# A change to a kernel

A Trainium2 kernel in raw Bass. Each change is traced through the code before it is run; then its result is given, and at the end why.

## The inputs

From the reference program:

~~~python
kernel_name = 'mk_prb_d2_jaxref_r8_fe89d1'
~~~

The reference program's inputs, by name, type and shape:

~~~text
L0_attn_x: float32 [32, 256, 128]
L0_attn_Wq: float32 [128, 128]
L0_attn_bq: float32 [128]
L0_attn_Wk: float32 [128, 128]
L0_attn_bk: float32 [128]
L0_attn_Wv: float32 [128, 128]
L0_attn_bv: float32 [128]
L0_attn_Wo: float32 [128, 128]
L0_attn_bo: float32 [128]
L0_attn_slopes: float32 [16]
L0_ffn_gate_w: float32 [128, 8]
L0_ffn_base_wgu: float32 [128, 704]
L0_ffn_base_wd: float32 [352, 128]
L0_ffn_exp_wgu: float32 [8, 128, 704]
L0_ffn_exp_wd: float32 [8, 352, 128]
L1_attn_Wq: float32 [128, 128]
L1_attn_bq: float32 [128]
L1_attn_Wk: float32 [128, 128]
L1_attn_bk: float32 [128]
L1_attn_Wv: float32 [128, 128]
L1_attn_bv: float32 [128]
L1_attn_Wo: float32 [128, 128]
L1_attn_bo: float32 [128]
L1_ffn_CB: float32 [128, 128]
L1_ffn_SCB: float32 [128]
L1_ffn_bias: float32 [128]
~~~

## The kernel

This version passes the check below.

~~~python
import numpy as np
from contextlib import ExitStack
import concourse.bass as bass
from concourse import mybir
BATCHES, SEQ, HID = 32, 256, 128
HEADS = 16
HEAD_DIM = HID // HEADS
INTER = 352
EXPERTS = 8
MLPS = EXPERTS + 1
QT = SEQ // 128
FT = -(-INTER // 128)
F_ROWS = [min(128, INTER - 128 * f) for f in range(FT)]
UNITS = MLPS * FT
TURNS = BATCHES - 1
EPS = 1e-5
DEPTH = 3
X_SCALE = 16.0
W_SCALE = 64.0
A_SCALE = 16.0
QK_SCALE = 32.0
SIGMA = QK_SCALE * QK_SCALE
GU_SCALE = X_SCALE * W_SCALE
Y_SCALE = A_SCALE * W_SCALE
STRIP = 64
PARTS = 8
MAX_ROW = PARTS * (HEAD_DIM - 1) + 3
FIELDS = (128, 128, EXPERTS, EXPERTS, HEADS, 3, 6)
HANDOVER = 15
def unit_of(w):
    u = (w - HANDOVER) % UNITS
    return u // FT, u % FT
ATTENTION = {
    0: ([], [("pv", 1, 3)], [("stats", 0, 0)]),
    1: ([("aggr", 0, 0), ("norm_ctx", 1, 3)], [("ctx_n", 1, 3), ("norm", 0, 0)], [("strips2", 1, 0)]),
    2: ([("max", 1, 0)], [("ctxT", 1, 0)], [("xn", 0, 0), ("exp", 0, 0)]),
    3: ([("max", 1, 1)], [("out", 1, 0)], [("exp", 0, 1)]),
    4: ([], [("pv", 0, 0)], [("hold", 1, 0), ("xT", 0, 0)]),
    5: ([("max", 1, 2)], [("exp", 0, 2)], [("norm_ctx", 0, 0)]),
    6: ([("ctx_n", 0, 0), ("max", 1, 3)], [("exp", 0, 3)], [("qk", 0, 0)]),
    7: ([], [("pv", 0, 1)], [("split_qk", 0, 0), ("v", 1, 0)]),
    8: ([("max", 1, 4)], [("exp", 0, 4)], [("norm_ctx", 0, 1), ("strips", 0, 0)]),
    9: ([("ctx_n", 0, 1), ("max", 1, 5)], [("exp", 0, 5)], [("router", 0, 0)]),
    10: ([("route", 0, 0)], [("pv", 0, 2), ("route", 0, 1)], [("split_x", 0, 0), ("route", 0, 2)]),
    11: ([("max", 1, 6), ("route", 0, 3)], [("exp", 0, 6), ("e2", 0, 0)], [("norm_ctx", 0, 2)]),
    12: ([("ctx_n", 0, 2), ("max", 1, 7), ("route", 0, 4)], [("exp", 0, 7), ("route", 0, 5)], [("route", 0, 6)]),
    13: ([("maxT", 1, 0)], [("pv", 0, 3), ("route", 0, 7)], [("strips2", 0, 0), ("route", 0, 8)]),
    14: ([("norm_ctx", 0, 3)], [("ctx_n", 0, 3)], []),
    15: ([("max", 0, 0)], [("ctxT", 0, 0)], [("exp", 1, 0)]),
    16: ([("max", 0, 1)], [("exp", 1, 1)], [("v", 0, 0), ("keep_x", 0, 0)]),
    17: ([], [("pv", 1, 0)], []),
    18: ([("max", 0, 2)], [("exp", 1, 2)], [("norm_ctx", 1, 0)]),
    19: ([("ctx_n", 1, 0), ("max", 0, 3)], [("out", 0, 0)], [("exp", 1, 3), ("start", 0, 0), ("load", 0, 0), ("stats", 1, 0)]),
    20: ([("aggr", 1, 0)], [("pv", 1, 1), ("norm", 1, 0)], [("xn", 1, 0)]),
    21: ([("max", 0, 4)], [("exp", 1, 4)], [("norm_ctx", 1, 1), ("ctx_n", 1, 1), ("xT", 1, 0)]),
    22: ([("max", 0, 5)], [("exp", 1, 5)], [("qk", 1, 0)]),
    23: ([], [("pv", 1, 2)], [("split_qk", 1, 0)]),
    24: ([("max", 0, 6)], [("exp", 1, 6)], [("norm_ctx", 1, 2), ("strips", 1, 0)]),
    25: ([("ctx_n", 1, 2), ("max", 0, 7)], [("exp", 1, 7)], [("dense", 1, 0)]),
    26: ([], [], [("maxT", 0, 0)]),
}
def order_of_stages():
    s = []
    for w in range(UNITS):
        before = [(w - k) % UNITS for k in range(4)]
        early, middle, late = ATTENTION[w]
        if unit_of(before[3])[1] == FT - 1:
            s.append(("y_read", 0, before[3]))
        up, gate = ("up", 0, w), ("gate_u", 0, before[1])
        s += [up, gate] if w else [gate, up]
        s += [("tanh", 0, w)] + early + [("gate_g", 0, w), ("high", 0, before[1]), ("low", 0, before[1])]
        s += middle + [("down", 0, before[2])] + late
    return s
STAGES = order_of_stages()
PIPE = ("up", "high", "tanh", "gate_g", "gate_u", "low", "down", "y_read")
def ahead_of_turns():
    keep, window = [], 0
    for s in STAGES:
        kind, l, n = s
        if kind in ("up",):
            window = n
        if kind in PIPE:
            u = (n - HANDOVER) % UNITS
            if n >= HANDOVER and window >= HANDOVER:
                keep.append(s)
        elif kind == "max" and l == 0:
            keep.append(s)
        elif l == 0 and kind in ("maxT", "stats", "aggr", "norm", "xn", "xT", "qk", "split_qk", "router", "route", "e2",
                                 "strips", "strips2", "v", "start", "load", "split_x", "keep_x"):
            keep.append(s)
    return keep
def with_weights(program):
    s, held, used = [], [], (UNITS - HANDOVER) // FT
    for stage in program:
        kind, _, n = stage
        if stage == ("xT", 0, 0):
            s += [("weights", 0, 0), ("slopes", 0, 0), ("slopes", 1, 0)]
        if kind == "up" and unit_of(n)[1] == 0:
            s.append(("weights", 0, unit_of(n)[0] + 1))
        if kind == "max":
            held.append(stage)
            s += [held.pop(0)] if len(held) > 2 else []
        else:
            s += held if kind == "maxT" else []
            s.append(stage)
    return s + [("weights", 0, m) for m in range(used + 1, MLPS)]
AHEAD = ahead_of_turns()
FIRST = with_weights(AHEAD)
FINAL = [s for s in STAGES if s not in AHEAD]
LAST = [s for s in STAGES if s[1] == 1 and s[0] in ("max", "exp", "pv", "norm_ctx", "ctx_n", "ctxT", "out", "hold", "v", "maxT", "strips2")]
END = [("pv", 1, 3), ("norm_ctx", 1, 3), ("ctx_n", 1, 3), ("ctxT", 1, 0), ("out", 1, 0)]
PROGRAMS = {"first": FIRST, "turn": STAGES, "final": FINAL, "last": LAST, "end": END}
MISC = ("xT", "qk", "v", "router", "maxT", "pv", "norm_ctx", "ctxT", "out", "dense")
RANK = {name: {s: n for n, s in enumerate(p)} for name, p in PROGRAMS.items()}
LINKS = {"stats": 1, "aggr": 1, "route": 1, "norm_ctx": 1, "split_x": 1}
class Signal:
    def __init__(self, sem, signals):
        self.sem, self.signals = sem, signals
        self.done, total = {}, {}
        for name, program in PROGRAMS.items():
            count, self.done[name] = 0, {}
            for s in program:
                count += signals(s)
                self.done[name][s] = count
            total[name] = count
        self.per = total["turn"]
        self.prime = self.per - total["first"]
        self.base, self.total = {"first": self.prime}, self.per * (TURNS + 1)
        for name in ("final", "last", "end"):
            self.base[name] = self.total
            self.total += total[name]
    def before(self, turn, here):
        return self.at(turn, here, here, self.signals(here))
    def at(self, turn, here, stage, short=0):
        name = turn if isinstance(turn, str) else "turn"
        rank = RANK[name]
        this = stage in rank and rank[stage] <= rank[here]
        if isinstance(turn, str):
            return self.base[name] + (self.done[name][stage] - short if this else 0)
        return (turn + (1 if this else 0)) * self.per + (self.done[name][stage] - short)
def of(*kinds, layer=None, number=1):
    return lambda s: number if s[0] in kinds and layer in (None, s[1]) else 0
def build(nc, x, w_mlp, w_sq, fields, b_row, k_rows, out):
    f32, f16, u32 = mybir.dt.float32, mybir.dt.float16, mybir.dt.uint32
    ALU, ACT, AX = mybir.AluOpType, mybir.ActivationFunctionType, mybir.AxisListType
    with ExitStack() as ctx:
        def sb(name, shape, dt=f32):
            return ctx.enter_context(nc.sbuf_tensor(name, shape, dt))
        def sem(name):
            return ctx.enter_context(nc.semaphore(name))
        w32 = sb("w32", [128, MLPS, 2 * INTER + FT * 128])
        wgu = sb("wgu", [128, 2, MLPS, 2, INTER], f16)
        wd = sb("wd", [128, 2, MLPS, FT, 128], f16)
        wsq = sb("wsq", [128, 8, 128])
        small = sb("small", [128, sum(FIELDS)])
        starts = [sum(FIELDS[:n]) for n in range(len(FIELDS))]
        ident, cbs, gates, iota, slope_cols, part_mask, bcol = (small[:, s:s + n] for s, n in zip(starts, FIELDS))
        slope32 = slope_cols.rearrange("p (l h) -> p l h", l=2)
        bcols = sb("bcols", [128, 4])
        brow = sb("brow", [128, 4, 128])
        bv_cols = sb("bv_cols", [128, 2, 128])
        slope_rest, slope_row = sb("slope_rest", [128, 2, HEADS // 2]), sb("slope_row", [128, 2, HEADS // 2])
        slope_part = sb("slope_part", [128, 3, 2, HEADS // 2], f16)
        x_in = sb("x_in", [128, QT, HID])
        acc = sb("acc", [128, QT, HID])
        x_mid = sb("x_mid", [128, QT, HID])
        res1 = sb("res1", [128, QT, HID])
        res_hold = sb("res_hold", [128, QT, HID])
        y_out = sb("y_out", [128, QT, HID])
        x16 = [sb("x16_late", [128, 2, SEQ], f16), sb("x16_early", [128, 2, SEQ], f16)]
        both = lambda name, shape, dt=f32: [sb(f"{name}{l}", shape, dt) for l in (0, 1)]
        stats, mv, rstd = both("stats", [128, QT, 6]), both("mv", [128, QT, 2]), both("rstd", [128, QT])
        var = both("var", [128, QT])
        minus_half = sb("minus_half", [128, QT])
        xn, xs = both("xn", [128, QT, HID]), both("xs", [128, SEQ])
        qk32, qk16 = both("qk32", [128, 2, SEQ]), both("qk16", [128, 2, 2, SEQ], f16)
        strips1, strips2 = both("strips1_", [128, 2, HEADS // 2, SEQ], f16), both("strips2_", [128, 2, HEADS // 2, SEQ], f16)
        V = both("V", [128, QT, HEADS, 32])
        row_max, max_t = both("row_max", [128, QT, HEADS]), both("max_t", [HEADS, SEQ], f16)
        ctx_n, ctx_t = both("ctx_n", [128, QT, HID]), both("ctx_t", [128, SEQ])
        prob = sb("prob", [128, 2, QT, 2, 2, SEQ])
        pv_sb = sb("pv_sb", [128, 2, SEQ])
        rden = sb("rden", [128, 2, QT, 4])
        tanh_sb, gated = sb("tanh_sb", [128, FT, SEQ]), sb("gated", [128, FT, SEQ])
        a32 = sb("a32", [128, DEPTH, SEQ])
        a16 = sb("a16", [128, DEPTH, 2, SEQ], f16)
        y_sb = sb("y_sb", [128, QT, HID])
        logit = sb("logit", [128, QT, EXPERTS])
        top = sb("top", [128, QT, 8])
        topi = sb("topi", [128, QT, 8], u32)
        topf = sb("topf", [128, QT, 2])
        gap, e2, den = sb("gap", [128, QT]), sb("e2", [128, QT]), sb("den", [128, QT])
        w12 = sb("w12", [128, QT, 2])
        pick = sb("pick", [128, 2, QT, EXPERTS])
        cw_next = sb("cw_next", [128, QT, EXPERTS])
        cw = sb("cw", [128, QT, EXPERTS])
        ps_max = ctx.enter_context(nc.psum_tensor("ps_max", [128, 2, 2, SEQ], f32))
        ps_exp = ctx.enter_context(nc.psum_tensor("ps_exp", [128, 2, 2, SEQ], f32))
        ps_gu = [ctx.enter_context(nc.psum_tensor(f"ps_gu{n}", [128, 2, SEQ], f32)) for n in (0, 1)]
        ps_y = ctx.enter_context(nc.psum_tensor("ps_y", [128, 512], f32))
        ps_misc = ctx.enter_context(nc.psum_tensor("ps_misc", [128, 512], f32))
        scratch = [nc.dram_tensor(f"scratch{l}", [2, 2, 128, SEQ], f16, kind="Internal").ap() for l in (0, 1)]
        consts_in, x_first, cleared, rows_in = sem("consts_in"), sem("x_first"), sem("cleared"), sem("rows_in")
        weights_in = [sem(f"weights_in{m}") for m in range(MLPS)]
        slopes_ready, slopes_spread = sem("slopes_ready"), sem("slopes_spread")
        bv_spread, bv_out, biases_ready = sem("bv_spread"), sem("bv_out"), sem("biases_ready")
        weights_high, weights_split = sem("weights_high"), sem("weights_split")
        by_stage = []
        def signal(name, *kinds, layer=None, number=1):
            by_stage.append(Signal(sem(name), of(*kinds, layer=layer, number=number)))
            return by_stage[-1]
        misc_full = signal("misc_full", *MISC)
        misc_out = signal("misc_out", "ctx_n", *(k for k in MISC if k != "norm_ctx"))
        max_full = signal("max_full", "max", number=2)
        max_used = signal("max_used", "max", number=2)
        exp_full = signal("exp_full", "exp")
        exp_used = signal("exp_used", "exp")
        gu_full = signal("gu_full", "up")
        tanh_done = signal("tanh_done", "tanh")
        gated_done = signal("gated_done", "gate_g")
        a_done = signal("a_done", "gate_u")
        hi_done = signal("hi_done", "high")
        lo_done = signal("lo_done", "low")
        y_full = Signal(sem("y_full"), lambda s: int(s[0] == "down" and unit_of(s[2])[1] == FT - 1))
        by_stage.append(y_full)
        y_read = signal("y_read", "y_read")
        y_added = signal("y_added", "y_read")
        acc_set = signal("acc_set", "start")
        cw_set = signal("cw_set", "start")
        x_loaded = signal("x_loaded", "load", number=16)
        var_done = signal("var_done", "norm")
        rstd_done = signal("rstd_done", "norm")
        res_set = signal("res_set", "norm", layer=1)
        held = signal("held", "hold")
        normed = signal("normed", "xn")
        x_split = signal("x_split", "split_x")
        x_kept = signal("x_kept", "keep_x")
        qk_high = signal("qk_high", "split_qk")
        qk_low = signal("qk_low", "split_qk")
        qk_written = signal("qk_written", "split_qk", number=16)
        qk_read = [signal(f"qk_read{l}", "strips", layer=l, number=96) for l in (0, 1)]
        copied = [signal(f"copied{l}", "strips2", layer=l, number=16) for l in (0, 1)]
        max_read = [signal(f"max_read{l}", "maxT", layer=l, number=32) for l in (0, 1)]
        gap_ready = Signal(sem("gap_ready"), lambda s: int(s == ("route", 0, 1)))
        by_stage.append(gap_ready)
        e2_ready = signal("e2_ready", "e2")
        stored = signal("stored", "out", layer=1, number=16)
        dve_link = Signal(sem("dve_link"), lambda s: LINKS.get(s[0], 0))
        by_stage.append(dve_link)
        CONSTS = 16 * 3
        def run(engine, stage):
            for s in FIRST:
                stage(*s, "first")
            engine.wait_ge(weights_split, MLPS)
            for g in by_stage:
                engine.wait_ge(g.sem, g.per)
            with engine.Fori(0, TURNS) as i:
                for s in STAGES:
                    stage(*s, i)
            for name in ("final", "last", "end"):
                for g in by_stage:
                    engine.wait_ge(g.sem, g.base[name])
                for s in PROGRAMS[name]:
                    stage(*s, name)
        block = ctx.enter_context(nc.Block())
        @block.sync
        def _(sp):
            for g in by_stage:
                if g.prime:
                    sp.sem_inc(g.sem, g.prime)
            sp.dma_start(small[:, :], fields).then_inc(consts_in, 16)
            sp.dma_start(x_in[:, :, :], x[0]).then_inc(x_first, 16)
            sp.dma_start(brow[:, :, :], b_row).then_inc(consts_in, 16)
            sp.dma_start(wsq[:, :, :], w_sq).then_inc(consts_in, 16)
            for m in (0, 1):
                sp.dma_start(w32[:, m, :], w_mlp[:, m, :]).then_inc(weights_in[m], 16)
            for l in (0, 1):
                for strips in (strips1[l], strips2[l]):
                    sp.dma_start(strips[:, 1, :, :], k_rows).then_inc(rows_in, 16)
            for m in range(2, MLPS):
                sp.dma_start(w32[:, m, :], w_mlp[:, m, :]).then_inc(weights_in[m], 16)
            def number(value):
                return value if isinstance(value, int) else sp.to_reg(value)
            def wait_first(signal, turn, here, stage):
                value = signal.at(turn, here, stage)
                if not isinstance(value, int):
                    value = sp.to_reg(value)
                    sp.wait_ge(cleared, 1)
                sp.wait_ge(signal.sem, value)
            def stage(kind, l, n, turn):
                here = (kind, l, n)
                if kind == "load":
                    wait_first(acc_set, turn, here, ("start", 0, 0))
                    batch = 1 if isinstance(turn, str) else turn + 2
                    sp.dma_start(x_in[:, :, :], x[batch]).then_inc(x_loaded.sem, 16)
                elif kind == "split_qk":
                    sp.wait_ge(qk_low.sem, qk_low.at(turn, here, here))
                    sp.dma_start(scratch[l].rearrange("a s p t -> p a s t"), qk16[l][:, :, :, :]).then_inc(qk_written.sem, 16)
                elif kind == "strips":
                    through = number(max_full.at(turn, here, ("max", l, 7)))
                    written, kept = number(qk_written.at(turn, here, ("split_qk", l, 0))), number(copied[l].at(turn, here, ("strips2", l, 0)))
                    sp.wait_ge(max_full.sem, through)
                    sp.wait_ge(copied[l].sem, kept)
                    sp.wait_ge(qk_written.sem, written)
                    for side, halves in ((0, (0, 0, 1)), (1, (0, 1, 0))):
                        for r, half in enumerate(halves):
                            sp.dma_start(strips1[l][r:128:PARTS, side, :, :],
                                         scratch[l][half, side].rearrange("(g p) t -> p g t", p=16)).then_inc(qk_read[l].sem, 16)
                elif kind == "strips2":
                    through, there = number(exp_full.at(turn, here, ("exp", l, 7))), number(qk_read[l].at(turn, here, ("strips", l, 0)))
                    sp.wait_ge(exp_full.sem, through)
                    sp.wait_ge(qk_read[l].sem, there)
                    sp.dma_start(strips2[l][:, :, :, :], strips1[l][:, :, :, :]).then_inc(copied[l].sem, 16)
                elif kind == "maxT":
                    there, copy = number(misc_out.at(turn, here, here)), number(copied[l].at(turn, here, ("strips2", l, 0)))
                    sp.wait_ge(misc_out.sem, there)
                    sp.wait_ge(copied[l].sem, copy)
                    for j in (0, 1):
                        row = STRIP * j + MAX_ROW
                        sp.dma_start(strips2[l][row:row + 1, 0, :, :], max_t[l][j:HEADS:2, :]).then_inc(max_read[l].sem, 16)
                elif kind == "out" and l == 1:
                    wait_first(misc_out, turn, here, here)
                    batch = {"final": TURNS, "last": TURNS + 1, "end": TURNS + 2}[turn] if isinstance(turn, str) else turn
                    sp.dma_start(out[batch], y_out[:, :, :]).then_inc(stored.sem, 16)
            run(sp, stage)
            sp.wait_ge(stored.sem, stored.total)
            sp.wait_ge(qk_written.sem, qk_written.total)
        @block.gpsimd
        def _(pool):
            nc.gpsimd.memset(minus_half[:, :], -0.5).then_inc(cleared, 1)
            pool.wait_ge(cleared, 1)
            pool.wait_ge(biases_ready, 1)
            pool.wait_ge(x_first, 16)
            def stage(kind, l, n, turn):
                here = (kind, l, n)
                if kind == "low":
                    rows, b = F_ROWS[unit_of(n)[1]], n % DEPTH
                    pool.wait_ge(hi_done.sem, hi_done.at(turn, here, ("high", 0, n)))
                    nc.gpsimd.tensor_tensor(a16[:rows, b, 1, :], a32[:rows, b, :], a16[:rows, b, 0, :],
                                            ALU.subtract).then_inc(lo_done.sem, 1)
                elif kind == "norm":
                    pool.wait_ge(var_done.sem, var_done.at(turn, here, here))
                    nc.gpsimd.tensor_tensor(rstd[l][:, :], var[l][:, :], minus_half[:, :], ALU.pow).then_inc(rstd_done.sem, 1)
                    if l:
                        pool.wait_ge(held.sem, held.at(turn, here, ("hold", 1, 0)))
                        nc.gpsimd.tensor_tensor(res1[:, :, :], x_mid[:, :, :], brow[:, 1:2, :].to_broadcast([128, QT, HID]), ALU.add).then_inc(res_set.sem, 1)
                elif kind == "split_qk":
                    pool.wait_ge(qk_high.sem, qk_high.at(turn, here, here))
                    nc.gpsimd.tensor_tensor(qk16[l][:, 1], qk32[l][:, :, :], qk16[l][:, 0], ALU.subtract).then_inc(qk_low.sem, 1)
                elif kind == "start":
                    pool.wait_ge(misc_out.sem, misc_out.at(turn, here, ("out", 0, 0)))
                    if not isinstance(turn, str):
                        pool.wait_ge(x_loaded.sem, x_loaded.at(turn, here, ("load", 0, 0)))
                    nc.gpsimd.tensor_tensor(acc[:, :, :], x_in[:, :, :], brow[:, 0:1, :].to_broadcast([128, QT, HID]), ALU.add).then_inc(acc_set.sem, 1)
                elif kind == "y_read":
                    pool.wait_ge(y_read.sem, y_read.at(turn, here, here))
                    pool.wait_ge(acc_set.sem, acc_set.at(turn, here, ("start", 0, 0)))
                    pool.wait_ge(y_added.sem, y_added.before(turn, here))
                    nc.gpsimd.tensor_tensor(acc[:, :, :], acc[:, :, :], y_sb[:, :, :], ALU.add).then_inc(y_added.sem, 1)
            run(pool, stage)
        @block.scalar
        def _(act):
            act.wait_ge(biases_ready, 1)
            def stage(kind, l, n, turn):
                here = (kind, l, n)
                if kind == "high":
                    rows, b = F_ROWS[unit_of(n)[1]], n % DEPTH
                    act.wait_ge(a_done.sem, a_done.at(turn, here, ("gate_u", 0, n)))
                    nc.scalar.activation(a16[:rows, b, 0, :], a32[:rows, b, :], ACT.Copy).then_inc(hi_done.sem, 1)
                elif kind == "weights":
                    act.wait_ge(weights_in[n], 16)
                    nc.scalar.activation(wgu[:, 0, n].rearrange("p s f -> p (s f)"), w32[:, n, 0:2 * INTER], ACT.Copy, scale=W_SCALE)
                    nc.scalar.activation(wd[:, 0, n].rearrange("p f n -> p (f n)"), w32[:, n, 2 * INTER:], ACT.Copy,
                                         scale=W_SCALE).then_inc(weights_high, 1)
                elif kind == "tanh":
                    rows = F_ROWS[unit_of(n)[1]]
                    act.wait_ge(gu_full.sem, gu_full.at(turn, here, ("up", 0, n)))
                    nc.scalar.activation(tanh_sb[:rows, n % FT, :], ps_gu[n % 2][:rows, 0, :], ACT.Tanh,
                                         scale=0.5 / GU_SCALE).then_inc(tanh_done.sem, 1)
                elif kind == "y_read":
                    m = unit_of(n)[0]
                    act.wait_ge(y_full.sem, y_full.at(turn, here, ("down", 0, n)))
                    act.wait_ge(y_added.sem, y_added.before(turn, here))
                    if m:
                        act.wait_ge(cw_set.sem, cw_set.at(turn, here, ("start", 0, 0)))
                    for t in range(QT):
                        by = cw[:, t, m - 1:m] if m else 1.0 / Y_SCALE
                        last = nc.scalar.activation(y_sb[:, t, :], ps_y[:, 128 * t:128 * t + 128], ACT.Copy, scale=by)
                    last.then_inc(y_read.sem, 1)
                elif kind == "exp":
                    act.wait_ge(exp_full.sem, exp_full.at(turn, here, here))
                    nc.scalar.activation(prob[:, n // 2 % 2, n % 2], ps_exp[:, :, :, :], ACT.Exp,
                                         scale=1.0 / SIGMA).then_inc(exp_used.sem, 1)
                elif kind in ("xT", "qk", "v", "maxT", "pv", "ctxT"):
                    act.wait_ge(misc_full.sem, misc_full.at(turn, here, here))
                    if kind == "xT":
                        last = nc.scalar.activation(xs[l][:, :], ps_misc[:, 0:SEQ], ACT.Copy, scale=X_SCALE)
                    elif kind == "qk":
                        nc.scalar.activation(qk32[l][:, 0, :], ps_misc[:, 0:SEQ], ACT.Identity, bias=bcols[:, 2 * l:2 * l + 1],
                                             scale=QK_SCALE / X_SCALE / float(np.sqrt(HEAD_DIM)))
                        last = nc.scalar.activation(qk32[l][:, 1, :], ps_misc[:, SEQ:2 * SEQ], ACT.Identity,
                                                    bias=bcols[:, 2 * l + 1:2 * l + 2], scale=QK_SCALE / X_SCALE)
                    elif kind == "v":
                        last = nc.scalar.activation(V[l][:, :, :, 0:HEAD_DIM],
                                                    ps_misc[:, 0:QT * HID].rearrange("p (t h d) -> p t h d", t=QT, d=HEAD_DIM),
                                                    ACT.Copy, scale=1.0 / X_SCALE)
                    elif kind == "maxT":
                        last = nc.scalar.activation(max_t[l][:, :], ps_misc[0:HEADS, 0:SEQ], ACT.Copy, scale=-1.0 / SIGMA)
                    elif kind == "pv":
                        last = nc.scalar.activation(pv_sb[:, n % 2, :], ps_misc[:, 0:SEQ], ACT.Copy)
                    else:
                        last = nc.scalar.activation(ctx_t[l][:, :], ps_misc[:, 0:SEQ], ACT.Copy)
                    last.then_inc(misc_out.sem, 1)
                elif kind == "e2":
                    act.wait_ge(gap_ready.sem, gap_ready.at(turn, here, ("route", 0, 1)))
                    nc.scalar.activation(e2[:, :], gap[:, :], ACT.Exp).then_inc(e2_ready.sem, 1)
            run(act, stage)
        @block.vector
        def _(dve):
            def number(value):
                return value if isinstance(value, int) else dve.to_reg(value)
            def stage(kind, l, n, turn):
                here = (kind, l, n)
                def linked(stage, plain=False):
                    value = number(dve_link.at(turn, here, stage))
                    if plain:
                        dve.wait_ge(consts_in, CONSTS)
                    dve.wait_ge(dve_link.sem, value)
                if kind == "weights":
                    dve.wait_ge(weights_in[n], 16)
                    dve.wait_ge(weights_high, n + 1)
                    for lo, hi, src in ((wgu[:, 1, n].rearrange("p s f -> p (s f)"), wgu[:, 0, n].rearrange("p s f -> p (s f)"), w32[:, n, 0:2 * INTER]),
                                        (wd[:, 1, n].rearrange("p f n -> p (f n)"), wd[:, 0, n].rearrange("p f n -> p (f n)"), w32[:, n, 2 * INTER:])):
                        last = nc.vector.scalar_tensor_tensor(lo, src, W_SCALE, hi, op0=ALU.mult, op1=ALU.subtract)
                    last.then_inc(weights_split, 1)
                elif kind == "slopes":
                    dve.wait_ge(slopes_ready, 1)
                    for strips in (strips1[l], strips2[l]):
                        last = nc.vector.tensor_copy(strips[:, 0, :, :], slope_row[:, l, :].unsqueeze(2).to_broadcast([128, HEADS // 2, SEQ]))
                    last.then_inc(slopes_spread, 1)
                elif kind == "start":
                    dve.wait_ge(y_read.sem, y_read.at(turn, here, ("y_read", 0, HANDOVER - 1)))
                    linked(("route", 0, 8))
                    nc.vector.tensor_copy(cw[:, :, :], cw_next[:, :, :]).then_inc(cw_set.sem, 1)
                elif kind == "stats":
                    src = x_mid if l else x_in
                    if l:
                        dve.wait_ge(misc_out.sem, misc_out.at(turn, here, ("out", 0, 0)))
                    elif isinstance(turn, str):
                        dve.wait_ge(x_first, 16)
                    else:
                        dve.wait_ge(x_loaded.sem, x_loaded.at(turn, here, ("load", 0, 0)))
                    for t in range(QT):
                        last = nc.vector.bn_stats(stats[l][:, t, :], src[:, t, :])
                    last.then_inc(dve_link.sem, 1)
                elif kind == "aggr":
                    linked(("stats", l, 0), plain=True)
                    for t in range(QT):
                        last = nc.vector.bn_aggr(mv[l][:, t, :], stats[l][:, t, :])
                    last.then_inc(dve_link.sem, 1)
                elif kind == "norm":
                    linked(("aggr", l, 0))
                    nc.vector.tensor_scalar(var[l][:, :], mv[l][:, :, 1], EPS, None, ALU.add).then_inc(var_done.sem, 1)
                elif kind == "xn":
                    src = x_mid if l else x_in
                    dve.wait_ge(rstd_done.sem, rstd_done.at(turn, here, ("norm", l, 0)))
                    for t in range(QT):
                        last = nc.vector.tensor_scalar(xn[l][:, t, :], src[:, t, :], mv[l][:, t, 0:1], rstd[l][:, t:t + 1],
                                                       ALU.subtract, ALU.mult)
                    last.then_inc(normed.sem, 1)
                elif kind == "max":
                    a, t = n // 2, n % 2
                    dst = row_max[l][:, t, 4 * a:4 * a + 4].rearrange("p (g j) -> p j g", j=2)
                    for j in (0, 1):
                        dve.wait_ge(max_full.sem, max_full.at(turn, here, here, 1 - j))
                        nc.vector.tensor_reduce(dst[:, j], ps_max[:, j], axis=AX.X, op=ALU.max).then_inc(max_used.sem, 1)
                elif kind == "gate_g":
                    rows = F_ROWS[unit_of(n)[1]]
                    dve.wait_ge(tanh_done.sem, tanh_done.at(turn, here, ("tanh", 0, n)))
                    nc.vector.scalar_tensor_tensor(gated[:rows, n % FT, :], tanh_sb[:rows, n % FT, :], 1.0,
                                                   ps_gu[n % 2][:rows, 0, :], op0=ALU.add, op1=ALU.mult).then_inc(gated_done.sem, 1)
                elif kind == "gate_u":
                    rows = F_ROWS[unit_of(n)[1]]
                    dve.wait_ge(gated_done.sem, gated_done.at(turn, here, ("gate_g", 0, n)))
                    nc.vector.scalar_tensor_tensor(a32[:rows, n % DEPTH, :], gated[:rows, n % FT, :], 0.5 * A_SCALE / GU_SCALE ** 2,
                                                   ps_gu[n % 2][:rows, 1, :], op0=ALU.mult, op1=ALU.mult).then_inc(a_done.sem, 1)
                elif kind == "split_qk":
                    dve.wait_ge(misc_out.sem, misc_out.at(turn, here, ("qk", l, 0)))
                    nc.vector.tensor_copy(qk16[l][:, 0], qk32[l][:, :, :]).then_inc(qk_high.sem, 1)
                elif kind == "split_x":
                    dve.wait_ge(x_kept.sem, x_kept.at(turn, here, ("keep_x", 0, 0)))
                    dve.wait_ge(gu_full.sem, gu_full.at(turn, here, ("up", 0, UNITS - 1)))
                    dve.wait_ge(misc_out.sem, misc_out.at(turn, here, ("xT", 0, 0)))
                    nc.vector.tensor_copy(x16[0][:, 0, :], xs[0][:, :]).then_inc(dve_link.sem, 1)
                    linked(here)
                    nc.vector.tensor_tensor(x16[0][:, 1, :], xs[0][:, :], x16[0][:, 0, :], ALU.subtract).then_inc(x_split.sem, 1)
                elif kind == "keep_x":
                    dve.wait_ge(gu_full.sem, gu_full.at(turn, here, ("up", 0, HANDOVER - 1)))
                    dve.wait_ge(x_split.sem, x_split.at(turn, here, ("split_x", 0, 0)))
                    nc.vector.tensor_copy(x16[1][:, :, :], x16[0][:, :, :]).then_inc(x_kept.sem, 1)
                elif kind == "router":
                    dve.wait_ge(misc_full.sem, misc_full.at(turn, here, here))
                    nc.vector.tensor_scalar(logit[:, :, :], ps_misc[:, 0:QT * EXPERTS].rearrange("p (t e) -> p t e", t=QT),
                                            1.0 / X_SCALE, None, ALU.mult).then_inc(misc_out.sem, 1)
                elif kind == "route":
                    if n:
                        linked(("route", 0, n - 1))
                    if n == 0:
                        value = number(misc_out.at(turn, here, ("router", 0, 0)))
                        dve.wait_ge(consts_in, CONSTS)
                        dve.wait_ge(misc_out.sem, value)
                        for t in range(QT):
                            last = nc.vector.max(top[:, t, :], logit[:, t, :])
                    elif n == 1:
                        nc.vector.tensor_tensor(gap[:, :], top[:, :, 1], top[:, :, 0], ALU.subtract).then_inc(gap_ready.sem, 1)
                        for t in range(QT):
                            last = nc.vector.max_index(topi[:, t, :], top[:, t, :], logit[:, t, :])
                    elif n == 2:
                        last = nc.vector.tensor_copy(topf[:, :, :], topi[:, :, 0:2])
                    elif n == 3:
                        last = nc.vector.tensor_tensor(pick[:, :, :, :], iota[:, :].unsqueeze(1).unsqueeze(1).to_broadcast([128, 2, QT, EXPERTS]),
                                                       topf[:, :, :].rearrange("p t c -> p c t").unsqueeze(3).to_broadcast([128, 2, QT, EXPERTS]),
                                                       ALU.is_equal)
                    elif n == 4:
                        dve.wait_ge(e2_ready.sem, e2_ready.at(turn, here, ("e2", 0, 0)))
                        last = nc.vector.tensor_scalar(den[:, :], e2[:, :], 1.0, Y_SCALE, ALU.add, ALU.mult)
                    elif n == 5:
                        last = nc.vector.reciprocal(w12[:, :, 0], den[:, :])
                    elif n == 6:
                        last = nc.vector.tensor_tensor(w12[:, :, 1], e2[:, :], w12[:, :, 0], ALU.mult)
                    elif n == 7:
                        last = nc.vector.tensor_tensor(pick[:, :, :, :], pick[:, :, :, :],
                                                       w12[:, :, :].rearrange("p t c -> p c t").unsqueeze(3).to_broadcast([128, 2, QT, EXPERTS]),
                                                       ALU.mult)
                    else:
                        last = nc.vector.tensor_tensor(cw_next[:, :, :], pick[:, 0], pick[:, 1], ALU.add)
                    last.then_inc(dve_link.sem, 1)
                elif kind == "norm_ctx":
                    dve.wait_ge(misc_full.sem, misc_full.at(turn, here, here))
                    src = ps_misc[:, 0:QT * 128].rearrange("p (t h d) -> p t h d", t=QT, d=32)
                    nc.vector.reciprocal(rden[:, n % 2], src[:, :, :, HEAD_DIM]).then_inc(dve_link.sem, 1)
                elif kind == "ctx_n":
                    linked(("norm_ctx", l, n))
                    src = ps_misc[:, 0:QT * 128].rearrange("p (t h d) -> p t h d", t=QT, d=32)
                    dst = ctx_n[l][:, :, 32 * n:32 * n + 32].rearrange("p t (h d) -> p t h d", d=HEAD_DIM)
                    nc.vector.tensor_tensor(dst, src[:, :, :, 0:HEAD_DIM], rden[:, n % 2].unsqueeze(3).to_broadcast([128, QT, 4, HEAD_DIM]),
                                            ALU.mult).then_inc(misc_out.sem, 1)
                elif kind == "hold":
                    dve.wait_ge(misc_out.sem, misc_out.at(turn, here, ("out", 1, 0)))
                    nc.vector.tensor_copy(res_hold[:, :, :], res1[:, :, :]).then_inc(held.sem, 1)
                elif kind in ("out", "dense"):
                    dve.wait_ge(misc_full.sem, misc_full.at(turn, here, here))
                    src = ps_misc[:, 0:QT * HID].rearrange("p (t d) -> p t d", t=QT)
                    if kind == "dense":
                        dve.wait_ge(res_set.sem, res_set.at(turn, here, ("norm", 1, 0)))
                        last = nc.vector.tensor_tensor(res1[:, :, :], src, res1[:, :, :], ALU.add)
                    elif l == 0:
                        dve.wait_ge(y_added.sem, y_added.at(turn, here, ("y_read", 0, HANDOVER - 1)))
                        last = nc.vector.tensor_tensor(x_mid[:, :, :], src, acc[:, :, :], ALU.add)
                    else:
                        dve.wait_ge(held.sem, held.at(turn, here, ("hold", 1, 0)))
                        dve.wait_ge(stored.sem, stored.before(turn, here))
                        last = nc.vector.tensor_tensor(y_out[:, :, :], src, res_hold[:, :, :], ALU.add)
                    last.then_inc(misc_out.sem, 1)
            chain = sem("setup_chain")
            done = [0]
            def then(ins):
                done[0] += 1
                ins.then_inc(chain, 1)
                dve.wait_ge(chain, done[0])
            for tile in (res1[:, :, :], res_hold[:, :, :], ctx_n[1][:, :, :], xs[1][:, :]):
                nc.vector.memset(tile, 0.0)
            nc.vector.memset(prob[:, :, :, :, :, :], 1.0)
            for l in (0, 1):
                last = nc.vector.memset(V[l][:, :, :, :], 0.0)
            then(last)
            for l in (0, 1):
                last = nc.vector.memset(V[l][:, :, :, HEAD_DIM:HEAD_DIM + 1], 1.0)
            dve.wait_ge(consts_in, CONSTS)
            for l in (0, 1):
                last = nc.vector.tensor_copy(bv_cols[:, l, :], bcol[:, 4 + l:5 + l].to_broadcast([128, 128]))
            last.then_inc(bv_spread, 1)
            then(nc.vector.tensor_scalar(slope32[:, :, :], slope32[:, :, :], SIGMA, None, ALU.mult))
            then(nc.vector.tensor_copy(slope_part[:, 0], slope32[:, :, :]))
            then(nc.vector.tensor_tensor(slope_rest[:, :, :], slope32[:, :, :], slope_part[:, 0], ALU.subtract))
            then(nc.vector.tensor_copy(slope_part[:, 1], slope_rest[:, :, :]))
            then(nc.vector.tensor_tensor(slope_part[:, 2], slope_rest[:, :, :], slope_part[:, 1], ALU.subtract))
            then(nc.vector.tensor_scalar(slope_row[:, :, :], slope_part[:, 0], part_mask[:, 0:1], None, ALU.mult))
            for r in (1, 2):
                last = nc.vector.scalar_tensor_tensor(slope_row[:, :, :], slope_part[:, r], part_mask[:, r:r + 1], slope_row[:, :, :],
                                                      op0=ALU.mult, op1=ALU.add)
                if r == 1:
                    then(last)
            last.then_inc(slopes_ready, 1)
            for l in (0, 1):
                nc.vector.tensor_scalar(bcols[:, 2 * l:2 * l + 1], bcol[:, 2 * l:2 * l + 1], QK_SCALE / float(np.sqrt(HEAD_DIM)), None, ALU.mult)
                nc.vector.tensor_scalar(bcols[:, 2 * l + 1:2 * l + 2], bcol[:, 2 * l + 1:2 * l + 2], QK_SCALE, None, ALU.mult)
            then(nc.vector.tensor_tensor(brow[:, 1], brow[:, 1], brow[:, 3], ALU.add))
            then(nc.vector.tensor_scalar(brow[:, 2, :], brow[:, 2, :], 1.0 / 127.0, 1.0 / X_SCALE, ALU.mult, ALU.mult))
            nc.vector.tensor_tensor(cbs[:, :], cbs[:, :], brow[:, 2, :], ALU.mult)
            dve.wait_ge(bv_out, 1)
            for l in (0, 1):
                last = nc.vector.tensor_tensor(brow[:, l, :], ps_misc[:, 128 * l:128 * l + 128], brow[:, l, :], ALU.add)
            last.then_inc(biases_ready, 1)
            run(dve, stage)
        @block.tensor
        def _(pe):
            def stage(kind, l, n, turn):
                here = (kind, l, n)
                if kind == "up":
                    m, f = unit_of(n)
                    rows = F_ROWS[f]
                    before = n - 2 if n >= 2 else UNITS - 1 - n
                    pe.wait_ge(a_done.sem, a_done.at(turn, here, ("gate_u", 0, before)))
                    if isinstance(turn, str) and turn == "first":
                        pe.wait_ge(weights_split, m + 1)
                    if n == HANDOVER:
                        pe.wait_ge(x_split.sem, x_split.at(turn, here, ("split_x", 0, 0)))
                    if n == 0:
                        pe.wait_ge(x_kept.sem, x_kept.at(turn, here, ("keep_x", 0, 0)))
                    for side in (0, 1):
                        cols = slice(128 * f, 128 * f + rows)
                        for k, (w_half, x_half) in enumerate(((0, 0), (0, 1), (1, 0))):
                            last = nc.tensor.matmul(ps_gu[n % 2][:rows, side, :], wgu[:, w_half, m, side, cols], x16[n < HANDOVER][:, x_half, :],
                                                    start=(k == 0), stop=(k == 2))
                    last.then_inc(gu_full.sem, 1)
                elif kind == "down":
                    m, f = unit_of(n)
                    rows = F_ROWS[f]
                    pe.wait_ge(lo_done.sem, lo_done.at(turn, here, ("low", 0, n)))
                    if f == 0:
                        pe.wait_ge(y_read.sem, y_read.at(turn, here, ("y_read", 0, (n - 1) % UNITS)))
                    for t in range(QT):
                        for k, (a_half, w_half) in enumerate(((0, 0), (0, 1), (1, 0))):
                            last = nc.tensor.matmul(ps_y[:, 128 * t:128 * t + 128], a16[:rows, n % DEPTH, a_half, 128 * t:128 * t + 128],
                                                    wd[:rows, w_half, m, f, :], start=(f == 0 and t == 0 and k == 0),
                                                    stop=(f == FT - 1 and k == 2), skip_group_check=True)
                    if f == FT - 1:
                        last.then_inc(y_full.sem, 1)
                elif kind in ("max", "exp"):
                    if kind == "max":
                        full, used, bank, src, one, other, rows = max_full, max_used, ps_max, strips1[l], 0, 1, MAX_ROW
                        if n == 0 and isinstance(turn, str) and turn == "first":
                            pe.wait_ge(slopes_spread, 2)
                        if n == 0:
                            pe.wait_ge(qk_read[l].sem, qk_read[l].at(turn, here, ("strips", l, 0)))
                    else:
                        full, used, bank, src, one, other, rows = exp_full, exp_used, ps_exp, strips2[l], 1, 0, MAX_ROW + 1
                        if n == 0:
                            pe.wait_ge(max_read[l].sem, max_read[l].at(turn, here, ("maxT", l, 0)))
                    a, t = n // 2, n % 2
                    for j in (0, 1):
                        if kind == "max" or j == 0:
                            pe.wait_ge(used.sem, used.before(turn, here) - (kind == "max" and j == 0))
                        for g in (0, 1):
                            strip = slice(STRIP * j, STRIP * j + rows)
                            last = nc.tensor.matmul(bank[:, j, g, :], src[strip, one, 2 * a + g, 128 * t:128 * t + 128],
                                                    src[strip, other, 2 * a + g, :], start=True, stop=True)
                        if kind == "max" or j == 1:
                            last.then_inc(full.sem, 1)
                elif kind in MISC:
                    pe.wait_ge(misc_out.sem, misc_out.before(turn, here))
                    if kind == "xT":
                        pe.wait_ge(normed.sem, normed.at(turn, here, ("xn", l, 0)))
                        for t in range(QT):
                            last = nc.tensor.transpose(ps_misc[:, 128 * t:128 * t + 128], xn[l][:, t, :], ident[:, :])
                    elif kind == "qk":
                        for side in (0, 1):
                            last = nc.tensor.matmul(ps_misc[:, SEQ * side:SEQ * (side + 1)], wsq[:, 4 * l + side, :], xs[l][:, :],
                                                    start=True, stop=True)
                    elif kind in ("v", "dense"):
                        for t in range(QT):
                            last = nc.tensor.matmul(ps_misc[:, 128 * t:128 * t + 128], xs[l][:, 128 * t:128 * t + 128],
                                                    wsq[:, 4 * l + 2, :] if kind == "v" else cbs[:, :], start=True, stop=True)
                    elif kind == "router":
                        for t in range(QT):
                            last = nc.tensor.matmul(ps_misc[:, EXPERTS * t:EXPERTS * (t + 1)], xs[l][:, 128 * t:128 * t + 128], gates[:, :],
                                                    start=True, stop=True)
                    elif kind == "maxT":
                        pe.wait_ge(max_used.sem, max_used.at(turn, here, ("max", l, 7)))
                        for t in range(QT):
                            last = nc.tensor.transpose(ps_misc[0:HEADS, 128 * t:128 * t + 128], row_max[l][:, t, :], ident[:, :])
                    elif kind == "pv":
                        pe.wait_ge(exp_used.sem, exp_used.at(turn, here, ("exp", l, 2 * n + 1)))
                        for t in range(QT):
                            for c in range(4):
                                last = nc.tensor.matmul(ps_misc[32 * c:32 * c + 32, 0:SEQ], V[l][:, t, 4 * n + c, :],
                                                        prob[:, n % 2, t, c % 2, c // 2, :], start=(t == 0), stop=(t == QT - 1))
                    elif kind == "norm_ctx":
                        for t in range(QT):
                            last = nc.tensor.transpose(ps_misc[:, 128 * t:128 * t + 128], pv_sb[:, n % 2, 128 * t:128 * t + 128], ident[:, :])
                    elif kind == "ctxT":
                        for t in range(QT):
                            last = nc.tensor.transpose(ps_misc[:, 128 * t:128 * t + 128], ctx_n[l][:, t, :], ident[:, :])
                    elif kind == "out":
                        for t in range(QT):
                            last = nc.tensor.matmul(ps_misc[:, 128 * t:128 * t + 128], ctx_t[l][:, 128 * t:128 * t + 128],
                                                    wsq[:, 4 * l + 3, :], start=True, stop=True)
                    last.then_inc(misc_full.sem, 1)
            pe.wait_ge(consts_in, CONSTS)
            pe.wait_ge(bv_spread, 1)
            for l in (0, 1):
                last = nc.tensor.matmul(ps_misc[:, 128 * l:128 * l + 128], bv_cols[:, l, :], wsq[:, 4 * l + 3, :], start=True, stop=True)
            last.then_inc(bv_out, 1)
            pe.wait_ge(biases_ready, 1)
            pe.wait_ge(rows_in, 64)
            run(pe, stage)
def kernel(**inputs):
    import concourse.bacc as bacc
    from concourse.bass_utils import run_bass_kernel_spmd
    a = {k: np.asarray(v) for k, v in inputs.items()}
    c = np.ascontiguousarray
    x = a["L0_attn_x"].reshape(BATCHES, QT, 128, HID).transpose(0, 2, 1, 3)
    x = np.concatenate([x, np.zeros((1,) + x.shape[1:], x.dtype)])
    w_gu = np.concatenate([a["L0_ffn_base_wgu"][None], a["L0_ffn_exp_wgu"]]).transpose(1, 0, 2)
    w_d = np.concatenate([a["L0_ffn_base_wd"][None], a["L0_ffn_exp_wd"]])
    w_d = np.pad(w_d, ((0, 0), (0, FT * 128 - INTER), (0, 0))).reshape(MLPS, FT, 128, HID).transpose(2, 0, 1, 3).reshape(128, MLPS, -1)
    w_sq = np.stack([a[f"L{l}_attn_W{n}"].T for l in (0, 1) for n in "qkvo"], 1)
    b_col = np.stack([a["L0_attn_bq"], a["L0_attn_bk"], a["L1_attn_bq"], a["L1_attn_bk"], a["L0_attn_bv"], a["L1_attn_bv"]], 1)
    rows = np.stack([a["L0_attn_bo"], a["L1_attn_bo"], a["L1_ffn_SCB"], a["L1_ffn_bias"]])
    b_row = np.broadcast_to(rows[None], (128, 4, 128))
    slopes1 = -np.power(np.float32(2.0), np.linspace(-4.0, -0.3, HEADS, dtype=np.float32)).astype(np.float32)
    both = np.stack([a["L0_attn_slopes"], slopes1])
    slopes, parts = np.zeros((128, 2, HEADS // 2), np.float32), np.zeros((128, 3), np.float32)
    k_rows = np.zeros((128, HEADS // 2, SEQ), np.float16)
    for j in (0, 1):
        for r in range(3):
            slopes[STRIP * j + PARTS * r + 3] = both[:, j::2]
            parts[STRIP * j + PARTS * r + 3, r] = 1
            k_rows[STRIP * j + PARTS * r + 3] = np.arange(SEQ)
        k_rows[STRIP * j + MAX_ROW] = SIGMA
    numbers = np.broadcast_to(np.arange(EXPERTS, dtype=np.float32), (128, EXPERTS))
    fields = [np.eye(128, dtype=np.float32), a["L1_ffn_CB"].T, a["L0_ffn_gate_w"], numbers, slopes.reshape(128, HEADS), parts, b_col]
    arrays = {
        "x": c(x), "w_mlp": c(np.concatenate([w_gu, w_d], 2)), "w_sq": c(w_sq), "fields": c(np.concatenate(fields, 1)),
        "b_row": c(b_row), "k_rows": k_rows,
    }
    nc = bacc.Bacc("TRN2", target_bir_lowering=False, num_devices=1)
    aps = [nc.dram_tensor(k, v.shape, mybir.dt.from_np(v.dtype), kind="ExternalInput").ap() for k, v in arrays.items()]
    out = nc.dram_tensor("out", (TURNS + 3, 128, QT, HID), mybir.dt.float32, kind="ExternalOutput").ap()
    build(nc, *aps, out)
    r = run_bass_kernel_spmd(nc, [arrays], core_ids=[0])
    return r.results[0]["out"][2:].transpose(0, 2, 1, 3).reshape(BATCHES, SEQ, HID)
~~~

## The check

Each version is built for the chip and then run in the instruction-level simulator with its race detector on. The run must end, and the outputs must be finite and agree with the reference within bounds. A version can fail by a data race, a semaphore race, a deadlock, NaN or inf, wrong values, a read of memory that it has not written, or a refusal by the build. The simulator fills memory that was never written with NaN and refuses most reads of bytes that still belong to an earlier tile.

## Change 1, to the kernel above

~~~diff
--- before.py
+++ after.py
@@ -99,16 +99,31 @@
             s.append(("weights", 0, unit_of(n)[0] + 1))
         if kind == "max":
             held.append(stage)
-            s += [held.pop(0)] if len(held) > 2 else []
+            s += [held.pop(0)] if len(held) > 4 else []
         else:
             s += held if kind == "maxT" else []
             s.append(stage)
     return s + [("weights", 0, m) for m in range(used + 1, MLPS)]
 AHEAD = ahead_of_turns()
 FIRST = with_weights(AHEAD)
-FINAL = [s for s in STAGES if s not in AHEAD]
-LAST = [s for s in STAGES if s[1] == 1 and s[0] in ("max", "exp", "pv", "norm_ctx", "ctx_n", "ctxT", "out", "hold", "v", "maxT", "strips2")]
-END = [("pv", 1, 3), ("norm_ctx", 1, 3), ("ctx_n", 1, 3), ("ctxT", 1, 0), ("out", 1, 0)]
+def merged(one, two=()):
+    s, one, two = [], list(one), list(two)
+    while one and two:
+        s += [one.pop(0), two.pop(0)]
+    return [t for stage in s + one + two for t in ([stage, ("ctx_n",) + stage[1:]] if stage[0] == "norm_ctx" else [stage])]
+def behind_the_loop():
+    turn = [s for s in STAGES if s not in AHEAD]
+    cut = turn.index(("out", 0, 0)) + 1
+    attends = [s for s in turn[cut:] if s[0] in ("exp", "pv", "norm_ctx") and s[1] == 1]
+    prepares = [s for s in turn[cut:] if s not in attends and s[0] != "ctx_n"]
+    pass_2 = [s for s in STAGES if s[1] == 1 and (s[0] == "exp" or s[0] in ("pv", "norm_ctx") and s[2] < 3)]
+    close = [("pv", 1, 3), ("norm_ctx", 1, 3), ("ctxT", 1, 0), ("out", 1, 0)]
+    beside = len(prepares) // 2
+    final = turn[:cut] + merged(prepares, attends[:beside])
+    left = attends[beside:] + close + [("hold", 1, 0), ("v", 1, 0), ("strips2", 1, 0)]
+    last = merged([("max", 1, n) for n in range(8)], left) + [("maxT", 1, 0)]
+    return final, last, merged(pass_2 + close)
+FINAL, LAST, END = behind_the_loop()
 PROGRAMS = {"first": FIRST, "turn": STAGES, "final": FINAL, "last": LAST, "end": END}
 MISC = ("xT", "qk", "v", "router", "maxT", "pv", "norm_ctx", "ctxT", "out", "dense")
 RANK = {name: {s: n for n, s in enumerate(p)} for name, p in PROGRAMS.items()}
@@ -125,19 +140,23 @@
             total[name] = count
         self.per = total["turn"]
         self.prime = self.per - total["first"]
-        self.base, self.total = {"first": self.prime}, self.per * (TURNS + 1)
+        self.start, self.total = {"first": self.prime, "turn": self.per * TURNS}, self.per * (TURNS + 1)
         for name in ("final", "last", "end"):
-            self.base[name] = self.total
+            self.start[name] = self.total
             self.total += total[name]
     def before(self, turn, here):
         return self.at(turn, here, here, self.signals(here))
     def at(self, turn, here, stage, short=0):
-        name = turn if isinstance(turn, str) else "turn"
-        rank = RANK[name]
-        this = stage in rank and rank[stage] <= rank[here]
-        if isinstance(turn, str):
-            return self.base[name] + (self.done[name][stage] - short if this else 0)
-        return (turn + (1 if this else 0)) * self.per + (self.done[name][stage] - short)
+        if not isinstance(turn, str):
+            this = RANK["turn"][stage] <= RANK["turn"][here]
+            return (turn + (1 if this else 0)) * self.per + (self.done["turn"][stage] - short)
+        if RANK[turn].get(stage, len(STAGES)) <= RANK[turn][here]:
+            return self.start[turn] + self.done[turn][stage] - short
+        earlier = list(PROGRAMS)[:list(PROGRAMS).index(turn)]
+        for name in reversed(earlier):
+            if stage in RANK[name]:
+                return self.start[name] + self.done[name][stage] - short
+        return self.prime
 def of(*kinds, layer=None, number=1):
     return lambda s: number if s[0] in kinds and layer in (None, s[1]) else 0
 def build(nc, x, w_mlp, w_sq, fields, b_row, k_rows, out):
@@ -258,8 +277,6 @@
                 for s in STAGES:
                     stage(*s, i)
             for name in ("final", "last", "end"):
-                for g in by_stage:
-                    engine.wait_ge(g.sem, g.base[name])
                 for s in PROGRAMS[name]:
                     stage(*s, name)
         block = ctx.enter_context(nc.Block())
~~~

### Trace

**Step 1. The hunks in order.**
- `with_weights`: the hold-back of `max` in FIRST goes from 2 to 4. This touches `ps_max`, `row_max[0]`, `max_full` and `max_used`.
- `merged` and `behind_the_loop`: new orders for FINAL, LAST and END (layer 1: `ps_misc`, `prob`, `strips1/2`, `res1`, `res_hold`, `V`).
- `Signal`: `base` becomes `start`, with a "turn" entry of `per * TURNS`. `at` now looks back through earlier programs.
- `run`: the full semaphore barriers before final, last and end go. The barrier between FIRST and the loop stays.

**Step 2. FIRST.** AHEAD holds eight `max` of layer 0 (windows 15 to 25). With `> 4`, ("max",0,0) is emitted where number 4 arrives, number 3 where 7 arrives, and 4 to 7 just before `maxT`. `held` is not emptied there, but AHEAD has one `maxT` only, so nothing is emitted twice. Does anything between need a `max`? `strips` of layer 0 asks for ("max",0,7), which lies later, so it gets `prime`. `maxT` follows all eight. No wait looks forward.

**Step 3. Values of `at`.** FIRST starts at `prime` and ends at `per`. Turn i gives (i+1)·per + done, so i = 30 gives 31·per + done, and `start["turn"]` is 31·per. FINAL starts at 32·per, which is the total after the loop. A stage already passed in the present program gives start + done; otherwise the nearest earlier program containing it is used. Could the default rank `len(STAGES)` be too small? FIRST covers about twelve of 27 windows plus some twenty inserted stages, well below `len(STAGES)`. `before` always finds its own stage and subtracts its own count.

**Step 4. The new lists by hand.** `turn[:cut]` is the old order up to ("out",0,0) in window 19. After it, prepares = stats, aggr, norm, xn, xT, qk, split_qk, strips, dense (9), and attends = exp3, pv1, exp4, norm_ctx1, exp5, pv2, exp6, norm_ctx2, exp7 (9). With beside = 4:
- FINAL tail: stats, exp3, aggr, pv1, norm, exp4, xn, norm_ctx1, ctx_n1, xT, qk, split_qk, strips, dense.
- LAST: max0, exp5, max1, pv2, max2, exp6, max3, norm_ctx2, ctx_n2, max4, exp7, max5, pv3, max6, norm_ctx3, ctx_n3, max7, ctxT, out, hold, v, strips2, maxT.
- END: exp0, exp1, pv0, exp2, norm_ctx0, ctx_n0, exp3, pv1, exp4, norm_ctx1, … exp7, pv3, norm_ctx3, ctx_n3, ctxT, out.

Outputs go to slots 31, 32 and 33, and the host takes `[2:]`, so 32 elements. Each of the three programs holds one layer-1 `out`, as `stored.total` assumes.

**Step 5. `prob` without barriers.** `exp` n writes slot n//2%2. Exp4 needs pv0 past (window 17: yes), exp6 in LAST needs pv1 past (FINAL), END's exp0 needs pv2 and exp2 needs pv3 (both LAST). ACT waits for `exp_full` of that exp. The Trainium skill's page on TensorE says matmuls start and complete in program order, so that count implies the earlier pv has finished reading. Each pv waits for `exp_used` of 2n+1: exp5 precedes pv2, exp7 precedes pv3.

**Step 6. `ps_misc`.** Does any stage take the bank between `norm_ctx` and `ctx_n`? `merged` puts `ctx_n` directly behind, and the next TensorE user waits for `misc_out.before`, which counts it. ACT and DVE both increment `misc_out`, but each increment needs a `misc_full` that TensorE gives only after the previous `misc_out`, so the increments are ordered, across program borders too.

**Step 7. Strips and scratch, layer 1.** FINAL's `strips` waits for max7 (window 12), for the window-1 copy and for `qk_written`. LAST's max0 waits for `qk_read[1]`, found in FINAL. LAST's `strips2` waits for exp7 of LAST and for those reads, so `strips2[1]` is replaced only after the exps of element 30. `maxT` then waits for `copied[1]`, and END's exp0 for `max_read[1]` in LAST. `max_t[1]` is rewritten after TensorE passed the exp0 that awaited the old DMAs. `qk32`, `qk16` and scratch are rewritten in FINAL after its max0, hence after the previous reads. Each DMA semaphore's former batch is awaited before its next one, as the DMA page's rule about shared semaphores demands.

**Step 8. Residual and V.** In LAST, `out` asks `held` for ("hold",1,0); hold is later there, so FINAL's value applies, which is element 30's residual. `hold` then waits for `misc_out` of `out`, and that count also covers `dense`, whose same-engine write of `res1` therefore has a semaphore. END's `out` takes LAST's `hold`. Pool's rewrite of `res1` in FINAL waits for FINAL's `hold`. `v` of LAST reads `xs[1]` of element 31 and overwrites `V[1]` after pv3 on TensorE. END's pv0 follows `maxT`, which waited for that write.

**Step 9. Loop to FINAL.** `up` 0 needs gate_u 26, FINAL's first stage, and `keep_x` from the turn. `up` 1 needs gate_u 25, from the turn. y_read 26 stands in FINAL window 2, before down 0. Out 0 waits for y_read 14, in window 17. `exp` of layer 0 gets its `maxT` from the turn. `V[0]` is covered by `misc_out.before`, which begins at 32·per.

**Step 10. Waits that went with the barrier.** The last turn's load into `x_in` (batch 32, the zero pad) is no longer awaited by anyone. Is that a race? No later stage in FINAL, LAST or END reads or writes `x_in`: layer-0 stats, xn and start are all AHEAD. `stats` of layer 1 reads `x_mid` behind `misc_out`. A pending increment of `x_loaded` meets no wait. `rstd`, `var` and `mv` of layer 1 keep their chain `linked`, `var_done`, `rstd_done`.

**Step 11. Deadlock.** Every engine runs one common stage list, and each value from `at` or `before` belongs to a stage at or before the present one. Within `max`, j = 0 and 1 are released as in the loop: `before - 1`, then `before`. `ctx_n2` between max3 and max4 on DVE needs only earlier work. No cycle forms.

**Step 12. Weighing.** No fault was found. The riskiest access is `strips2` in LAST, overwriting what element 30's exps read; `sp.wait_ge(exp_full.sem, through)` closes it, with `held.at` closing the residual. By the printed lines no later stage touches what the unawaited load writes. The forecast is a pass.

Verdict before the run: it passes the check (chance of passing: 89 in 100).

### Result

The version passed the check.

## Why change 1 passed

A near version failed with a data race:

~~~text
PsumBankConflict: PSUM bank conflict (core 0): DVE READ(ps_misc) and the earlier PE WRITE(ps_misc) both use PSUM bank 7, partitions 0-31, and nothing orders them: the earlier instruction is PE instruction #17896 and engine DVE is only synchronized with PE instructions through #17894.
Prior Instruction I-4063 :  PE Matmult out=[dt.float32@ps_misc_set+128:[[512, 128], [1, 128]]] in=[dt.float32@small_set:[[297, 128], [1, 128]], dt.float32@xn1_set+128:[[256, 128], [1, 128]]] start_tensor_calc=True stop_tensor_calc=True is_transpose=True tile_size=(128, 128) tile_position=(0, 0)  update:S[misc_full]++1
[cut]
~~~

From that version to this one:

~~~diff
--- before.py
+++ after.py
@@ -107,21 +107,21 @@
 AHEAD = ahead_of_turns()
 FIRST = with_weights(AHEAD)
-def merged(one, two):
+def merged(one, two=()):
     s, one, two = [], list(one), list(two)
     while one and two:
         s += [one.pop(0), two.pop(0)]
-    return s + one + two
+    return [t for stage in s + one + two for t in ([stage, ("ctx_n",) + stage[1:]] if stage[0] == "norm_ctx" else [stage])]
 def behind_the_loop():
     turn = [s for s in STAGES if s not in AHEAD]
     cut = turn.index(("out", 0, 0)) + 1
-    attends = [s for s in turn[cut:] if s[0] in ("exp", "pv", "norm_ctx", "ctx_n")]
-    prepares = [s for s in turn[cut:] if s not in attends]
-    pass_2 = [s for s in STAGES if s[1] == 1 and s[0] in ("exp", "pv", "norm_ctx", "ctx_n") and s[2] < 3 or s[:2] == ("exp", 1)]
-    close = [("pv", 1, 3), ("norm_ctx", 1, 3), ("ctx_n", 1, 3), ("ctxT", 1, 0), ("out", 1, 0)]
+    attends = [s for s in turn[cut:] if s[0] in ("exp", "pv", "norm_ctx") and s[1] == 1]
+    prepares = [s for s in turn[cut:] if s not in attends and s[0] != "ctx_n"]
+    pass_2 = [s for s in STAGES if s[1] == 1 and (s[0] == "exp" or s[0] in ("pv", "norm_ctx") and s[2] < 3)]
+    close = [("pv", 1, 3), ("norm_ctx", 1, 3), ("ctxT", 1, 0), ("out", 1, 0)]
     beside = len(prepares) // 2
     final = turn[:cut] + merged(prepares, attends[:beside])
     left = attends[beside:] + close + [("hold", 1, 0), ("v", 1, 0), ("strips2", 1, 0)]
     last = merged([("max", 1, n) for n in range(8)], left) + [("maxT", 1, 0)]
-    return final, last, pass_2 + close
+    return final, last, merged(pass_2 + close)
 FINAL, LAST, END = behind_the_loop()
 PROGRAMS = {"first": FIRST, "turn": STAGES, "final": FINAL, "last": LAST, "end": END}
~~~

The place most easily broken is `ps_misc`, one bank that both layers' small products share. `norm_ctx` is left out of `misc_out`; only `ctx_n` releases the bank after it. The next TensorE stage waits for `misc_out.before(turn, here)`, which counts only stages already passed in program order. The code's rule is therefore that no other `ps_misc` stage may stand between a `norm_ctx` and its `ctx_n`. `merged` now enforces this by emitting `[stage, ("ctx_n",) + stage[1:]]`.

In the near version `ctx_n` was an item of `attends`. With `beside` equal to 4, FINAL took exp3, pv1, exp4 and norm_ctx1, and ctx_n1 fell to LAST. `xT` came directly behind norm_ctx1 and its wait was already met by pv1's release. The message's earlier write is #17896, a transpose of `xn1` into `ps_misc`, while DVE is synchronized through #17894. That fits norm_ctx1's second transpose, so the DVE read is likely its `reciprocal`; the message does not name the stage.

In the kernel before the change the order of `ATTENTION[21]` and the separate `END` list kept the pair together. Other dropped orders, such as `strips2` and `res_hold`, are held by `at`, which now looks up the nearest earlier program.

On a chip. No chip run of this version is shown, and a pass in the simulator leaves that open.

The trace in hindsight. The forecast was right. Step 6 decided it: `ctx_n` directly behind `norm_ctx`, and the next user's `misc_out.before` counting it. That is the very order the near version lacked. One figure in step 3 is false: "some twenty inserted stages"; `with_weights` inserts 11, namely nine `weights` and two `slopes`. The conclusion that ranks in FIRST stay below `len(STAGES)` still holds, since FINAL's share of `STAGES` far exceeds 11. The orders of step 4, the `prob` slots of step 5 and the values of step 9 recount correctly. The simulator's pass agrees with steps 10 and 11 on the unawaited last load and the absence of a deadlock. No step rested on left-out lines.

To carry over. When stage lists around a shared PSUM bank are reordered or interleaved, find each stage that fills the bank without counting in its release semaphore, and check in every new list that its releasing stage comes before the bank's next user.
